# A change to a kernel

A Trainium2 kernel in raw Bass. Each change is traced through the code before it is run; then its result is given, and at the end why.

## The inputs

From the reference program:

~~~python
kernel_name = 'mk_metaformer_d1_conv_nchw128_r2_fd9990'
~~~

The reference program's inputs, by name, type and shape:

~~~text
x: float32 [16, 64, 36, 100]
L0_conv_w_d: float32 [64, 64, 1, 9]
L0_conv_w_u: float32 [64, 64, 1, 9]
L0_conv_w_r: float32 [64, 64, 9, 1]
L0_conv_w_l: float32 [64, 64, 9, 1]
L0_ffn_router_w: float32 [64, 8]
L0_ffn_router_b: float32 [8]
L0_ffn_expert_w: float32 [8, 64, 64]
L0_ffn_expert_b: float32 [8, 64]
~~~

## The kernel

This version passes the check below.

~~~python
from contextlib import ExitStack
import concourse.bass as bass
from concourse import mybir
F32 = mybir.dt.float32
F32R = mybir.dt.float32r
ALU = mybir.AluOpType
ACT = mybir.ActivationFunctionType
AX = mybir.AxisListType
def metaformer_kernel(nc, x, w_d, w_u, w_r, w_l, router_w, router_b, expert_w, expert_b, out):
    B, C, H, W = x.shape
    TAPS = w_d.shape[-1]
    E = expert_w.shape[0]
    P = 2 * C
    HP, WP = H // 2, W // 2
    SH = TAPS // 2 + 1
    SHIFTS = [0, -1, 1, -2, 2]
    TAPE = TAPS + 1
    G = 2
    BG = B // G
    REG = B * W
    NV, NH = BG * WP, HP * BG
    CH = 4
    BC = B // CH
    NC = REG // CH
    TN = 128
    TILES = -(-REG // TN)
    TAIL = REG - (TILES - 1) * TN
    NG = TILES * 2
    BIG = 1.0e30
    ctx = ExitStack()
    with ctx:
        def sb(name, shape, dt=F32):
            return ctx.enter_context(nc.sbuf_tensor(name, shape, dt))
        def sem(name):
            return ctx.enter_context(nc.semaphore(name))
        act_buf = sb("act_buf", [P, HP * REG])
        rows = act_buf[:, :].rearrange("p (h b w) -> p h b w", h=H, b=B)
        cols = act_buf[:, :].rearrange("p (j b w) -> p j b w", j=HP, b=B)
        x_in = sb("x_in", [P, 2, B, W])
        parts = sb("parts", [P, 2 * 2 * REG], F32R)
        nwv = SH * P
        vw = parts[:, 0:4 * nwv].rearrange("p (k l s m) -> p k l s m", k=2, l=2, s=SH)
        NPAD = BG * (WP + 2)
        carry = parts[:, 4 * nwv:4 * nwv + 2 * G * NPAD].rearrange("p (l g b w) -> p l g b w", l=2, g=G, b=BG)
        tok = parts[:, :].rearrange("p (s l n) -> p s l n", s=2, l=2)
        NSM = NG * E
        scratch = sb("scratch", [P, 2 * E * P + 6 * NSM])
        raw_w = scratch[:, 0:4 * C * TAPS].rearrange("p (k n) -> p k n", k=4)
        tape = act_buf[:, (HP * REG - 4 * C * TAPE):].rearrange("p (k t c) -> p k t c", k=4, t=TAPE)
        new_row = scratch[:, 0:2 * 2 * G * NV].rearrange("p (a q g n) -> p a q g n", a=2, q=2, g=G)
        sm = scratch[:, 2 * E * P:].rearrange("p (k n e) -> p k n e", k=6, e=E)
        logit, hit, first = (sm[:, k] for k in range(3))
        gate = [sm[:, 3], sm[:, 4]]
        logit_row = scratch[:, 2 * E * P:2 * E * P + NSM].rearrange("p (t n) -> p t n", n=2 * E)
        late = sb("late", [P, SH * 2 * P])
        hw = late[:, 0:2 * nwv].rearrange("p (k s m) -> p k s m", k=2, s=SH)
        more = sb("more", [P, E * P])
        x_parts = sb("x_parts", [P, 2, 2, NC], F32R)
        sq_parts = parts[:, 2 * 2 * REG - 2 * 2 * NC:].rearrange("p (b l n) -> p b l n", b=2, l=2)
        gated = [scratch[:, 0:E * P], scratch[:, E * P:2 * E * P], late[:, 0:E * P], more[:, :]]
        gated = [g.rearrange("p (e m) -> p e m", e=E) for g in gated]
        early = act_buf[:, (HP - 8) * REG:(HP - 8) * REG + 3 * 4 * NC].rearrange("p (k b n) -> p k b n", k=3, b=4)
        kbuf = sb("kbuf", [P, G, HP, BG])
        sq = sb("sq", [P, 2, NC])
        lnv = sb("lnv", [P, 2, NC])
        rstd = sb("rstd", [P, 2, NC])
        ident = sb("ident", [P, P])
        mean_w = sb("mean_w", [P, P])
        center_w = sb("center_w", [P, P])
        mean_r = sb("mean_r", [P, P], F32R)
        center_r = sb("center_r", [P, P], F32R)
        eps_c = sb("eps_c", [P, 3])
        rank_w = sb("rank_w", [P, NG, E])
        ew = sb("ew", [P, E * C + E])
        eb = sb("eb", [P, E * C + E])
        em = sb("em", [P, 2, E * C], F32R)
        rm = sb("rm", [P, 2, 2, E], F32R)
        best = sb("best", [P, 3, NG])
        twin = [ctx.enter_context(nc.psum_tensor(f"twin{i}", [P, 2, 512], F32)) for i in range(4)]
        banks = [twin[i // 2][:, i % 2] for i in range(8)]
        CONV = [0, 1]
        CEN, VAR = [2, 3], [4, 5]
        TLN = [4, 5]
        LOG, SUM = 6, 7
        PREP = [6, 7]
        FILL_D, FILL_V = [0, 1, 2, 3], [4, 5, 7, 4]
        ACT_TILES = (2, 4, 5, 6, 7, 8, 9, 10)
        TERMS = [(0, 0), (0, 1), (1, 0)]
        LAG = 2
        SEQ = 2 * TILES
        QUAD = 4
        GROUPS = -(-TILES // QUAD)
        def act_gates(j, p):
            return len(ACT_TILES) * j + sum(a <= p for a in ACT_TILES)
        def stage_of(k):
            k = k % SEQ
            return k % 4 if k < SEQ - 6 else (k - (SEQ - 6)) % 3
        def stage(slot, p):
            return gated[stage_of(TILES * slot + p)]
        def stage_age(slot, p):
            k = TILES * slot + p
            return next(d for d in range(1, SEQ) if stage_of(k - d) == stage_of(k))
        def later(n):
            return not isinstance(n, int) or n > 0
        SMN = 17
        GAP_STEP = 8
        EX_STEP = 12
        STEP_AT = [(7, 0), (7, 1), (7, 2), (8, 0), (8, 1), (8, 2), (9, 0), (9, 1), (9, 2), (10, 0), (10, 1), (10, 2),
                   (11, 0), (11, 1), (11, 2), (12, 0), (12, 1)]
        LOGITS_AT = (4, 5, 5, 6)
        EXP_TILE = STEP_AT[GAP_STEP - 1][0] + 1
        s_wraw_v = sem("s_wraw_v")
        s_wraw_h = sem("s_wraw_h")
        s_eraw = sem("s_eraw")
        s_x = [sem("s_x0"), sem("s_x1")]
        s_id0 = sem("s_id0")
        s_id = sem("s_id")
        s_cst = sem("s_cst")
        s_tape0 = sem("s_tape0")
        s_tape = sem("s_tape")
        s_wt = sem("s_wt")
        s_wh = sem("s_wh")
        s_wv = sem("s_wv")
        s_cmean = sem("s_cmean")
        s_em = sem("s_em")
        s_cr = sem("s_cr")
        s_xp = sem("s_xp")
        s_sqa = sem("s_sqa")
        s_sqb = sem("s_sqb")
        s_d = sem("s_d")
        s_sq = sem("s_sq")
        s_v = sem("s_v")
        s_ln = sem("s_ln")
        s_r = sem("s_r")
        s_xn = sem("s_xn")
        s_h = [sem(f"s_h{g}") for g in range(G)]
        s_l = [sem(f"s_l{g}") for g in range(G)]
        s_mm = [sem(f"s_mm{g}") for g in range(G)]
        s_new = [sem(f"s_new{g}") for g in range(G)]
        s_trv = sem("s_trv")
        s_tra = sem("s_tra")
        s_k = [sem(f"s_k{g}") for g in range(G)]
        s_hm = [sem(f"s_hm{g}") for g in range(G)]
        s_cb = [sem(f"s_cb{g}") for g in range(G)]
        s_t = sem("s_t")
        s_d2 = sem("s_d2")
        s_sq2 = sem("s_sq2")
        s_v2 = sem("s_v2")
        s_ln2 = sem("s_ln2")
        s_r2 = sem("s_r2")
        s_xn2 = sem("s_xn2")
        s_th = sem("s_th")
        s_tl = sem("s_tl")
        s_lt = sem("s_lt")
        s_sm = sem("s_sm")
        s_ex = sem("s_ex")
        s_p = sem("s_p")
        s_g = sem("s_g")
        s_ga = sem("s_ga")
        s_ps = sem("s_ps")
        s_y = sem("s_y")
        s_o = sem("s_o")
        s_out = sem("s_out")
        block = ctx.enter_context(nc.Block())
        def pair_view(dram, j, q):
            return dram.rearrange("b c (j q) w -> q j c b w", q=2)[q, j]
        def load_conv(engine, k, w):
            for q in range(2):
                engine.dma_start(raw_w[q * C:(q + 1) * C, k], w.rearrange("o i a b -> o (i a b)")).then_inc(s_wraw_v if k < 2 else s_wraw_h, 16)
        @block.sync
        def _(sp):
            def load(j, slot):
                for q in range(2):
                    sp.dma_start(x_in[q * C:(q + 1) * C, slot], pair_view(x, j, q)).then_inc(s_x[slot], 16)
            load(0, 0)
            load(1, 1)
            load_conv(sp, 2, w_r)
            load_conv(sp, 3, w_l)
            for q in range(2):
                half = slice(q * C, (q + 1) * C)
                sp.dma_start(ew[half, 0:E * C].rearrange("p (e c) -> p e c", e=E),
                              expert_w.rearrange("e d c -> d e c")).then_inc(s_eraw, 16)
                sp.dma_start(ew[half, E * C:], router_w).then_inc(s_eraw, 16)
            sp.dma_start(eb[:, 0:E * C],
                          expert_b.rearrange("(o e) c -> o (e c)", o=1).broadcast_to([P, E * C])).then_inc(s_eraw, 16)
            sp.dma_start(eb[:, E * C:], router_b.rearrange("(o e) -> o e", o=1).broadcast_to([P, E])).then_inc(s_eraw, 16)
            with sp.Fori(1, HP // 2) as i:
                for slot in range(2):
                    sp.wait_ge(s_d, 2 * CH * i - CH + CH * slot)
                    load(2 * i + slot, slot)
            for slot in range(2):
                sp.wait_ge(s_d, CH * (HP - 1 + slot))
                load(slot, slot)
            def store(j):
                sp.wait_ge(s_o, 2 + GROUPS * (j + 1))
                for q in range(2):
                    sp.dma_start(pair_view(out, j, q), cols[q * C:(q + 1) * C, j]).then_inc(s_out, 16)
            def reload(j, slot):
                sp.wait_ge(s_t, CH * (j - 1))
                load(j, slot)
            reload(2, 0)
            with sp.Fori(0, HP // 2 - 2) as i:
                for slot in range(2):
                    reload(2 * i + slot + 3, 1 - slot)
                    store(2 * i + slot)
            reload(HP - 1, 1)
            for j in range(HP - 4, HP):
                store(j)
            sp.wait_ge(s_out, HP * 32)
        @block.gpsimd
        def _(pool):
            nc.gpsimd.memset(ident[:, :], 0.0).then_inc(s_id0, 1)
            pool.wait_ge(s_id0, 1)
            nc.gpsimd.affine_select(out=ident[:, :], in_=ident[:, :], compare_op=ALU.not_equal, fill=1.0,
                                    base=0, pattern=[[-1, P]], channel_multiplier=1).then_inc(s_id, 1)
            zero = eps_c[:, 2:3]
            def split_x(slot, c, n, b):
                m = n - 2 * CH
                src = x_in[:, slot, c * BC:(c + 1) * BC].rearrange("p b w -> p (b w)")
                pool.wait_ge(s_d, n - 1)
                nc.gpsimd.tensor_tensor(x_parts[:, b, 0], src, zero.to_broadcast([P, NC]), ALU.add).then_inc(s_xp, 1)
                pool.wait_ge(s_xp, 2 * m + 1)
                nc.gpsimd.tensor_tensor(x_parts[:, b, 1], src, x_parts[:, b, 0].bitcast(F32), ALU.subtract).then_inc(s_xp, 1)
            with pool.Fori(1, HP // 2) as i:
                for slot in range(2):
                    pool.wait_ge(s_x[slot], 32 * (i + 1))
                    for c in range(CH):
                        split_x(slot, c, CH * (2 * i + slot) + c, c % 2)
            def residual(j, slot, c):
                t = cols[:, j, c * BC:(c + 1) * BC]
                nc.gpsimd.tensor_tensor(t, t, x_in[:, slot, c * BC:(c + 1) * BC], ALU.add).then_inc(s_t, 1)
            def pair_sums(j, slot, p):
                pool.wait_ge(s_g, TILES * j + p + 1)
                if p in ACT_TILES:
                    pool.wait_ge(s_ga, act_gates(j, p))
                buf = stage(slot, p)
                nc.gpsimd.tensor_tensor(buf[:, 0:4], buf[:, 0:4], buf[:, 4:8], ALU.add).then_inc(s_ps, 1)
            def region(j, slot, ahead, visit):
                for p in range(TILES):
                    if ahead is not None and p in (6, 8, 10, 12):
                        if p == 6:
                            pool.wait_ge(s_x[slot], 32 * (HP // 2 + visit))
                        residual(ahead, slot, p // 2 - 3)
                    if j is not None:
                        pair_sums(j, slot, p)
            for g in range(G):
                pool.wait_ge(s_cb[g], 2 * W - 2)
            region(None, 0, 0, 1)
            region(None, 1, 1, 1)
            region(0, 0, 2, 2)
            with pool.Fori(1, HP // 2 - 1) as i:
                region(2 * i - 1, 1, 2 * i + 1, i + 1)
                region(2 * i, 0, 2 * i + 2, i + 2)
            region(HP - 3, 1, HP - 1, HP // 2)
            region(HP - 2, 0, None, None)
            region(HP - 1, 1, None, None)
        NCST = 4 + E + 3 + 1
        @block.scalar
        def _(act):
            load_conv(act, 0, w_d)
            load_conv(act, 1, w_u)
            nc.scalar.preload_act_table_set("natural_log_exp_and_others")
            def square(n, b):
                act.wait_ge(s_d, n + 1)
                for dst in (sq_parts[:, b, 0], sq[:, b]):
                    act.activation(dst, banks[CEN[b]][:, 0:NC], ACT.Square).then_inc(s_sqa, 1)
            def inv_std(n, b):
                act.wait_ge(s_v, n + 1)
                act.wait_ge(s_xn, n + 1)
                act.activation(lnv[:, b], banks[VAR[b]][:, 0:NC], ACT.Ln, bias=eps_c[:, 0:1]).then_inc(s_ln, 1)
                act.wait_ge(s_ln, n + 1)
                act.activation(rstd[:, b], lnv[:, b], ACT.Exp, scale=-0.5).then_inc(s_r, 1)
            act.wait_ge(s_cst, NCST)
            for k in range(2 * CH + 2):
                if k < 2 * CH:
                    act.wait_ge(s_d, k + 1)
                    act.activation(early[:, 0, k % 4], banks[k % 4][:, 0:NC], ACT.Square).then_inc(s_sq, 1)
                if k >= 2:
                    act.wait_ge(s_v, k - 1)
                    if k >= 6:
                        act.wait_ge(s_xn, k - 3)
                    act.activation(early[:, 1, (k - 2) % 4], banks[4 + (k - 2) % 4][:, 0:NC], ACT.Ln,
                                   bias=eps_c[:, 0:1]).then_inc(s_ln, 1)
                    act.wait_ge(s_ln, k - 1)
                    act.activation(early[:, 2, (k - 2) % 4], early[:, 1, (k - 2) % 4], ACT.Exp,
                                   scale=-0.5).then_inc(s_r, 1)
            for n in range(8):
                k = n // 2
                act.wait_ge(s_wt, n + 1)
                lo, hi = (0, 4) if n % 2 == 0 else (4, SH)
                dst = vw[:, k, 0, lo:hi] if k < 2 else hw[:, k - 2, lo:hi]
                act.activation(dst, banks[n][:, 0:(hi - lo) * P].rearrange("p (s m) -> p s m", m=P),
                               ACT.Copy).then_inc(s_wh, 1)
            act.wait_ge(s_xn, 2 + 2 * CH)
            for g in range(G):
                act.activation(carry[:, 0, g, :, 1:WP + 1],
                               rows[:, 0, g * BG:(g + 1) * BG], ACT.Copy).then_inc(s_h[g], 1)
            def down_round(t, g):
                act.wait_ge(s_new[g], t)
                act.activation(carry[:, 0, g, :, 1:WP + 1],
                               rows[:, t, g * BG:(g + 1) * BG], ACT.Copy).then_inc(s_h[g], 1)
            def down_pair(i, norm):
                for m in range(CH):
                    if norm:
                        square(CH * (i + 2) + m, m % 2)
                    down_round(2 * i + 1 + m // G, m % G)
                    if norm:
                        inv_std(CH * (i + 2) + m, m % 2)
            with act.Fori(0, (HP - 2) // 2) as i:
                for u in range(2):
                    down_pair(2 * i + u, True)
            down_pair(HP - 2, False)
            for g in range(G):
                down_round(H - 1, g)
            def round_row(t, par, q):
                for g in range(G):
                    act.wait_ge(s_new[g], t)
                    act.activation(carry[:, 0, g, :, 1:WP + 1],
                                   new_row[:, par, q, g].rearrange("p (b w) -> p b w", b=BG), ACT.Copy).then_inc(s_h[g], 1)
            def move_cross(j, par):
                for g in range(G):
                    for q in range(2):
                        dst = cols[q * C:(q + 1) * C, j, g * BG:(g + 1) * BG].rearrange("p b (w a) -> p b w a", a=2)[:, :, :, 1 - q]
                        src = new_row[(1 - q) * C:(2 - q) * C, par, q, g].rearrange("p (b w) -> p b w", b=BG)
                        act.activation(dst, src, ACT.Copy).then_inc(s_tra, 1)
            round_row(H, 1, 0)
            act.wait_ge(s_trv, G)
            move_cross(HP - 1, 1)
            with act.Fori(0, (HP - 2) // 2) as i:
                for par in range(2):
                    t = 4 * i + 2 * par + H + 1
                    round_row(t, par, 1)
                    round_row(t + 1, par, 0)
                    move_cross(HP - 2 - par - 2 * i, par)
            round_row(2 * H - 3, 0, 1)
            for g in range(G):
                act.wait_ge(s_new[g], 2 * H - 2)
            move_cross(0, 0)
            def copy_back(u, w):
                for g in range(G):
                    act.wait_ge(s_k[g], u + 1)
                    act.activation(cols[:, :, g * BG:(g + 1) * BG, w], kbuf[:, g], ACT.Copy).then_inc(s_cb[g], 1)
            with act.Fori(1, W) as u:
                copy_back(u, u)
            with act.Fori(W, 2 * W - 2) as u:
                w = u * -1 + (2 * W - 2)
                copy_back(u, w)
            def norm_square(j, c, bank=None):
                act.wait_ge(s_d2, CH * j + c + 1)
                src = banks[TLN[c % 2] if bank is None else bank]
                act.activation(sq[:, c % 2], src[:, 0:NC], ACT.Square).then_inc(s_sq2, 1)
            def norm_std(j, c, bank=None):
                n = CH * j + c
                src = banks[TLN[1 - c % 2] if bank is None else bank]
                act.wait_ge(s_v2, n + 1)
                act.activation(lnv[:, c % 2], src[:, 0:NC], ACT.Ln, bias=eps_c[:, 1:2]).then_inc(s_ln2, 1)
                act.wait_ge(s_ln2, n + 1)
                act.activation(rstd[:, c % 2], lnv[:, c % 2], ACT.Exp, scale=-0.5).then_inc(s_r2, 1)
            def first_part(j, slot, c, bank=None):
                xn = banks[TLN[c % 2] if bank is None else bank]
                act.wait_ge(s_xn2, CH * j + c + 1)
                if c == 0 and later(j - 1):
                    act.wait_ge(s_p, TILES * (j - 1))
                act.activation(tok[:, slot, 0, c * NC:(c + 1) * NC], xn[:, 0:NC], ACT.Identity, bias=1.0).then_inc(s_th, 1)
            def exponential(j):
                act.wait_ge(s_sm, SMN * j + GAP_STEP)
                act.activation(best[:, 1], best[:, 0], ACT.Exp).then_inc(s_ex, 1)
            def gate_odd(j, slot, p):
                n = TILES * j + p
                act.wait_ge(s_sm, SMN * (j + 1))
                if later(n - stage_age(slot, p) + 1):
                    act.wait_ge(s_y, n - stage_age(slot, p) + 1)
                act.wait_ge(s_p, n + 1)
                for e in range(E):
                    last = act.activation(stage(slot, p)[:, e, C:P], twin[(TILES * slot + p) % 2][:, 1, e * C:(e + 1) * C],
                                          ACT.Copy, scale=gate[slot][:, 2 * p + 1, e:e + 1])
                last.then_inc(s_ga, 1)
            def region(j, slot, now, ahead):
                for p in range(TILES):
                    if now is not None and p == EXP_TILE:
                        exponential(now)
                    if now is not None and j is not None:
                        if p in (0, 2, 4):
                            first_part(now, 1 - slot, p // 2 + 1)
                        if p in (0, 2):
                            norm_square(now, p // 2 + 2)
                        if p in (1, 3):
                            norm_std(now, (p + 3) // 2)
                    if ahead is not None:
                        if p == 9:
                            norm_square(ahead, 0)
                        if p == 10:
                            norm_std(ahead, 0)
                        if p == 11:
                            first_part(ahead, slot, 0)
                            norm_square(ahead, 1)
                        if p == 12:
                            norm_std(ahead, 1)
                    if j is not None and p in ACT_TILES:
                        gate_odd(j, slot, p)
            norm_square(0, 0, FILL_D[0])
            for c in range(CH):
                if c < CH - 1:
                    norm_square(0, c + 1, FILL_D[c + 1])
                if c >= 2:
                    act.wait_ge(s_xn2, c - 1)
                norm_std(0, c, FILL_V[c])
                first_part(0, 0, c, FILL_D[c])
            region(None, 1, 0, 1)
            region(0, 0, 1, 2)
            with act.Fori(1, HP // 2 - 1) as i:
                region(2 * i - 1, 1, 2 * i, 2 * i + 1)
                region(2 * i, 0, 2 * i + 1, 2 * i + 2)
            region(HP - 3, 1, HP - 2, HP - 1)
            region(HP - 2, 0, HP - 1, None)
            region(HP - 1, 1, None, None)
        @block.vector
        def _(dve):
            nc.vector.memset(best[:, :, :], 0.0).then_inc(s_xn, 2)
            for edge in (0, WP + 1):
                for k in range(2):
                    nc.vector.memset(carry[:, k, :, :, edge].bitcast(F32), 0.0).then_inc(s_tape0, 1)
            for q in range(2):
                nc.vector.memset(tape[q * C:(q + 1) * C, :, (1 - q) * TAPS], 0.0).then_inc(s_tape0, 1)
            nc.vector.memset(lnv[:, 0, 0:1], 0.0).then_inc(s_o, 2)
            nc.vector.memset(lnv[:, 0, 1:2], 0.0).then_inc(s_tra, 1)
            for g in range(G):
                nc.vector.memset(lnv[:, 1, g:g + 1], 0.0).then_inc(s_cb[g], 1)
            for q in range(2):
                for a in range(2):
                    nc.vector.memset(mean_w[q * C:(q + 1) * C, a * C:(a + 1) * C],
                                     1.0 / C if a == q else 0.0).then_inc(s_cst, 1)
            for e in range(E):
                nc.vector.memset(rank_w[:, :, e], float(E - e)).then_inc(s_cst, 1)
            nc.vector.memset(eps_c[:, 0:1], 1.0e-6).then_inc(s_cst, 1)
            nc.vector.memset(eps_c[:, 1:2], 1.0e-5).then_inc(s_cst, 1)
            nc.vector.memset(eps_c[:, 2:3], 0.0).then_inc(s_cst, 1)
            dve.wait_ge(s_id, 1)
            dve.wait_ge(s_cst, 4)
            nc.vector.tensor_tensor(center_w[:, :], ident[:, :], mean_w[:, :], ALU.subtract).then_inc(s_cst, 1)
            dve.wait_ge(s_wraw_v, 4 * 16)
            dve.wait_ge(s_tape0, 6)
            def space_taps(k):
                for q in range(2):
                    nc.vector.tensor_copy(tape[q * C:(q + 1) * C, k, q:q + TAPS],
                                          raw_w[q * C:(q + 1) * C, k].rearrange("p (c t) -> p t c", t=TAPS)).then_inc(s_tape, 1)
            space_taps(0)
            space_taps(1)
            dve.wait_ge(s_cst, NCST)
            nc.vector.tensor_copy(mean_r[:, :], mean_w[:, :]).then_inc(s_cr, 1)
            nc.vector.tensor_copy(center_r[:, :], center_w[:, :]).then_inc(s_cr, 1)
            def normalise_rows(n, b, j, c, centred=None, inv=None):
                if centred is None:
                    centred, inv = banks[CEN[b]][:, 0:NC], rstd[:, b]
                dve.wait_ge(s_r, n + 1)
                for q in range(2):
                    for a in range(2):
                        half = slice(q * C, (q + 1) * C)
                        src = centred[half].rearrange("p (b w a) -> p b w a", b=BC, a=2)[:, :, :, a]
                        scl = inv[half].rearrange("p (b w a) -> p b w a", b=BC, a=2)[:, :, :, a]
                        last = nc.vector.tensor_tensor(rows[a * C:(a + 1) * C, 2 * j + q, c * BC:(c + 1) * BC],
                                                       src, scl, ALU.mult)
                last.then_inc(s_xn, 1)
            for k in range(2 * CH):
                normalise_rows(k, k % 4, k // CH, k % CH, banks[k % 4][:, 0:NC], early[:, 2, k % 4])
            dve.wait_ge(s_wraw_h, 4 * 16)
            space_taps(2)
            space_taps(3)
            for n in range(4):
                lo, hi = (0, 4) if n % 2 == 0 else (4, SH)
                dve.wait_ge(s_wh, n + 1)
                nc.vector.tensor_tensor(vw[:, n // 2, 1, lo:hi], banks[n][:, 0:(hi - lo) * P].rearrange("p (s m) -> p s m", m=P),
                                        vw[:, n // 2, 0, lo:hi].bitcast(F32), ALU.subtract).then_inc(s_wv, 1)
            for g in range(G):
                dve.wait_ge(s_h[g], 1)
                nc.vector.tensor_tensor(carry[:, 1, g, :, 1:WP + 1], rows[:, 0, g * BG:(g + 1) * BG],
                                        carry[:, 0, g, :, 1:WP + 1].bitcast(F32),
                                        ALU.subtract).then_inc(s_l[g], 1)
            dve.wait_ge(s_cmean, 1)
            dve.wait_ge(s_eraw, 6 * 16)
            nc.vector.tensor_tensor(ew[:, 0:E * C], ew[:, 0:E * C], banks[PREP[0]][:, 0:E * C], ALU.subtract).then_inc(s_em, 1)
            nc.vector.tensor_tensor(ew[:, E * C:], ew[:, E * C:], banks[PREP[1]][:, 0:E], ALU.subtract).then_inc(s_em, 1)
            dve.wait_ge(s_em, 2)
            nc.vector.scalar_tensor_tensor(ew[:, :], eb[:, :], 1.0 / C, ew[:, :], ALU.mult, ALU.add).then_inc(s_em, 1)
            dve.wait_ge(s_em, 3)
            nc.vector.tensor_copy(em[:, 0], ew[:, 0:E * C]).then_inc(s_em, 1)
            nc.vector.memset(rm[:, :, :, :].bitcast(F32), 0.0).then_inc(s_em, 1)
            dve.wait_ge(s_em, 5)
            for q in range(2):
                half = slice(q * C, (q + 1) * C)
                nc.vector.tensor_copy(rm[half, 0, q], ew[half, E * C:]).then_inc(s_em, 1)
            nc.vector.tensor_tensor(em[:, 1], ew[:, 0:E * C], em[:, 0].bitcast(F32), ALU.subtract).then_inc(s_em, 1)
            dve.wait_ge(s_em, 7)
            for q in range(2):
                half = slice(q * C, (q + 1) * C)
                nc.vector.tensor_tensor(rm[half, 1, q], ew[half, E * C:], rm[half, 0, q].bitcast(F32), ALU.subtract).then_inc(s_em, 1)
            def down_step(t, g, between):
                row = rows[:, t, g * BG:(g + 1) * BG]
                conv = banks[CONV[g]][:, 0:NV].rearrange("p (b w) -> p b w", b=BG)
                dve.wait_ge(s_mm[g], t)
                nc.vector.scalar_tensor_tensor(row, conv, 0.0, row, ALU.max, ALU.add).then_inc(s_new[g], 1)
                between()
                dve.wait_ge(s_h[g], t + 1)
                nc.vector.tensor_tensor(carry[:, 1, g, :, 1:WP + 1], row,
                                        carry[:, 0, g, :, 1:WP + 1].bitcast(F32), ALU.subtract).then_inc(s_l[g], 1)
            def down_pair(i, before, norm):
                for m in range(CH):
                    def between():
                        if norm:
                            n = CH * i + m + 1
                            dve.wait_ge(s_sqa, 2 * n)
                            nc.vector.tensor_tensor(sq_parts[:, m % 2, 1], sq[:, m % 2],
                                                    sq_parts[:, m % 2, 0].bitcast(F32), ALU.subtract).then_inc(s_sqb, 1)
                        if m == 0 and before:
                            normalise_rows(CH * (i + 1) + CH - 1, 1, i + 1, CH - 1)
                        if m > 0 and norm:
                            normalise_rows(CH * (i + 2) + m - 1, (m - 1) % 2, i + 2, m - 1)
                    down_step(2 * i + 1 + m // G, m % G, between)
            down_pair(0, False, True)
            down_pair(1, True, True)
            with dve.Fori(1, (HP - 2) // 2) as i:
                for u in range(2):
                    down_pair(2 * i + u, True, True)
            down_pair(HP - 2, True, False)
            for g in range(G):
                down_step(H - 1, g, lambda: None)
            def up_step(t, h, par, q):
                for g in range(G):
                    row = rows[:, h, g * BG:(g + 1) * BG].rearrange("p b w -> p (b w)")
                    dve.wait_ge(s_mm[g], t)
                    nc.vector.scalar_tensor_tensor(new_row[:, par, q, g], banks[CONV[g]][:, 0:NV], 0.0, row,
                                                   ALU.max, ALU.add).then_inc(s_new[g], 1)
                    dve.wait_ge(s_h[g], t + 1)
                    nc.vector.tensor_tensor(carry[:, 1, g, :, 1:WP + 1],
                                            new_row[:, par, q, g].rearrange("p (b w) -> p b w", b=BG),
                                            carry[:, 0, g, :, 1:WP + 1].bitcast(F32), ALU.subtract).then_inc(s_l[g], 1)
            def move_same(j, par):
                for g in range(G):
                    for q in range(2):
                        half = slice(q * C, (q + 1) * C)
                        dst = cols[half, j, g * BG:(g + 1) * BG].rearrange("p b (w a) -> p b w a", a=2)[:, :, :, q]
                        src = new_row[half, par, q, g].rearrange("p (b w) -> p b w", b=BG)
                        nc.vector.tensor_copy(dst, src).then_inc(s_trv, 1)
            PM = 2 * G
            for g in range(G):
                nc.vector.tensor_copy(new_row[:, 1, 1, g].rearrange("p (b w) -> p b w", b=BG),
                                      rows[:, H - 1, g * BG:(g + 1) * BG]).then_inc(s_trv, 1)
            up_step(H, H - 2, 1, 0)
            dve.wait_ge(s_trv, G)
            move_same(HP - 1, 1)
            with dve.Fori(0, (HP - 2) // 2) as i:
                h_odd = [i * -4 + (H - 3 - 2 * par) for par in range(2)]
                h_even = [i * -4 + (H - 4 - 2 * par) for par in range(2)]
                for par in range(2):
                    t = 4 * i + 2 * par + H + 1
                    if par == 1:
                        dve.wait_ge(s_tra, PM * (2 * i + 1) + 1)
                    else:
                        dve.wait_ge(s_tra, PM * 2 * i + 1)
                    up_step(t, h_odd[par], par, 1)
                    up_step(t + 1, h_even[par], par, 0)
                    move_same(HP - 2 - par - 2 * i, par)
            dve.wait_ge(s_tra, PM * (HP - 2) + 1)
            up_step(2 * H - 3, 1, 0, 1)
            for g in range(G):
                nc.vector.tensor_copy(new_row[:, 0, 0, g].rearrange("p (b w) -> p b w", b=BG),
                                      rows[:, 0, g * BG:(g + 1) * BG]).then_inc(s_new[g], 1)
            for g in range(G):
                dve.wait_ge(s_new[g], 2 * H - 2)
            move_same(0, 0)
            dve.wait_ge(s_tra, PM * HP + 1)
            dve.wait_ge(s_trv, G + PM * HP)
            for g in range(G):
                nc.vector.tensor_copy(kbuf[:, g], cols[:, :, g * BG:(g + 1) * BG, 0]).then_inc(s_k[g], 1)
            def col_step(u, w):
                for g in range(G):
                    dve.wait_ge(s_hm[g], u)
                    dve.wait_ge(s_cb[g], u)
                    nc.vector.scalar_tensor_tensor(kbuf[:, g], banks[CONV[g]][:, 0:NH].rearrange("p (j b) -> p j b", j=HP), 0.0,
                                                   cols[:, :, g * BG:(g + 1) * BG, w], ALU.max, ALU.add).then_inc(s_k[g], 1)
            with dve.Fori(1, W) as u:
                col_step(u, u)
            with dve.Fori(W, 2 * W - 2) as u:
                w = u * -1 + (2 * W - 2)
                col_step(u, w)
            def flat(j):
                return cols[:, j].rearrange("p b w -> p (b w)")
            def normalise(j, c, bank=None):
                n = CH * j + c
                xn = banks[TLN[c % 2] if bank is None else bank][:, 0:NC]
                dve.wait_ge(s_r2, n + 1)
                nc.vector.tensor_tensor(xn, xn, rstd[:, c % 2], ALU.mult).then_inc(s_xn2, 1)
            def second_part(j, slot, c, bank=None):
                xn = banks[TLN[c % 2] if bank is None else bank]
                dve.wait_ge(s_th, CH * j + c + 1)
                span = slice(c * NC, (c + 1) * NC)
                nc.vector.scalar_tensor_tensor(tok[:, slot, 1, span], xn[:, 0:NC], 1.0, tok[:, slot, 0, span].bitcast(F32),
                                               ALU.add, ALU.subtract).then_inc(s_tl, 1)
            def spread(v):
                return v.unsqueeze(2).to_broadcast([P, NG, E])
            gap, ex, inv = (best[:, k] for k in range(3))
            work = banks[LOG][:, 0:2 * NSM].rearrange("p (k n e) -> p k n e", k=2, e=E)
            small = banks[LOG][:, 2 * NSM:2 * NSM + 3 * NG].rearrange("p (k n) -> p k n", k=3)
            m1, idx, den = (small[:, k] for k in range(3))
            def softmax_steps(j, slot):
                v = nc.vector
                return [
                    lambda: v.tensor_reduce(logit_row, banks[LOG][:, 0:2 * NSM].rearrange("p (t l n) -> p t n l", l=2, n=2 * E), AX.X, ALU.add),
                    lambda: v.tensor_reduce(m1, logit, AX.X, ALU.max),
                    lambda: v.tensor_tensor(work[:, 0], logit, spread(m1), ALU.subtract),
                    lambda: v.scalar_tensor_tensor(hit, work[:, 0], 0.0, rank_w[:, :, :], ALU.is_equal, ALU.mult),
                    lambda: v.tensor_reduce(idx, hit, AX.X, ALU.max),
                    lambda: v.tensor_tensor(first, rank_w[:, :, :], spread(idx), ALU.is_equal),
                    lambda: v.scalar_tensor_tensor(work[:, 1], first, -BIG, work[:, 0], ALU.mult, ALU.add),
                    lambda: v.tensor_reduce(gap, work[:, 1], AX.X, ALU.max),
                    lambda: v.tensor_tensor(work[:, 1], work[:, 1], spread(gap), ALU.subtract),
                    lambda: v.scalar_tensor_tensor(hit, work[:, 1], 0.0, rank_w[:, :, :], ALU.is_equal, ALU.mult),
                    lambda: v.tensor_reduce(idx, hit, AX.X, ALU.max),
                    lambda: v.tensor_tensor(work[:, 0], rank_w[:, :, :], spread(idx), ALU.is_equal),
                    lambda: v.tensor_scalar(den, ex, 1.0, None, ALU.add),
                    lambda: v.reciprocal(inv, den),
                    lambda: v.tensor_tensor(work[:, 1], work[:, 0], spread(ex), ALU.mult),
                    lambda: v.tensor_tensor(work[:, 0], work[:, 1], first, ALU.add),
                    lambda: v.tensor_tensor(gate[slot], work[:, 0], spread(inv), ALU.mult),
                ]
            def softmax(j, slot, at):
                steps = softmax_steps(j, slot)
                for k in range(SMN):
                    if STEP_AT[k] == at:
                        if k == 0:
                            dve.wait_ge(s_lt, j + 1)
                        elif k == EX_STEP:
                            dve.wait_ge(s_ex, j + 1)
                        if k > 0:
                            dve.wait_ge(s_sm, SMN * j + k)
                        steps[k]().then_inc(s_sm, 1)
            def gate_tile(j, slot, p):
                n = TILES * j + p
                if p == 0:
                    dve.wait_ge(s_sm, SMN * (j + 1))
                if later(n - stage_age(slot, p) + 1):
                    dve.wait_ge(s_y, n - stage_age(slot, p) + 1)
                dve.wait_ge(s_p, n + 1)
                qs = 1 if p in ACT_TILES else 2
                src = twin[(TILES * slot + p) % 2][:, 0:qs].rearrange("p q (e c) -> p q e c", e=E)
                scl = gate[slot][:, 2 * p:2 * p + qs].unsqueeze(3).to_broadcast([P, qs, E, C])
                dst = stage(slot, p)[:, :, 0:qs * C].rearrange("p e (q c) -> p q e c", q=qs)
                nc.vector.tensor_tensor(dst, src, scl, ALU.mult).then_inc(s_g, 1)
            def add_out(j, g):
                lo, hi = g * QUAD, min((g + 1) * QUAD, TILES)
                width, off = (QUAD * TN, 0) if hi < TILES else (TAIL, TN - TAIL)
                dst = flat(j)[:, lo * TN:lo * TN + width]
                dve.wait_ge(s_y, TILES * j + hi)
                nc.vector.tensor_tensor(dst, banks[SUM][:, off:off + width], dst, ALU.add).then_inc(s_o, 1)
            def add_behind(j, p):
                for g in range(GROUPS):
                    end = min((g + 1) * QUAD, TILES) - 1 + LAG
                    if end == p:
                        add_out(j, g)
                    elif end == TILES + p and later(j):
                        add_out(j - 1, g)
            def region(j, slot, now, ahead):
                for p in range(TILES):
                    if now is not None and j is not None and p in (0, 2, 4):
                        normalise(now, p // 2 + 1)
                    if ahead is not None and p == 11:
                        normalise(ahead, 0)
                    for part in range(3):
                        if j is not None:
                            if part == 2:
                                add_behind(j, p)
                            elif part == 0:
                                gate_tile(j, slot, p)
                        if now is not None:
                            softmax(now, 1 - slot, (p, part))
                    if now is not None and j is not None and p in (0, 2, 4):
                        second_part(now, 1 - slot, p // 2 + 1)
                    if ahead is not None and p == 11:
                        second_part(ahead, slot, 0)
            for c in range(CH):
                normalise(0, c, FILL_D[c])
                second_part(0, 0, c, FILL_D[c])
            region(None, 1, 0, 1)
            region(0, 0, 1, 2)
            with dve.Fori(1, HP // 2 - 1) as i:
                region(2 * i - 1, 1, 2 * i, 2 * i + 1)
                region(2 * i, 0, 2 * i + 1, 2 * i + 2)
            region(HP - 3, 1, HP - 2, HP - 1)
            region(HP - 2, 0, HP - 1, None)
            region(HP - 1, 1, None, None)
            for g in range(GROUPS):
                if min((g + 1) * QUAD, TILES) - 1 + LAG >= TILES:
                    add_out(HP - 1, g)
        @block.tensor
        def _(pe):
            mm = nc.tensor.matmul
            def center(n, b):
                pe.wait_ge(s_xn, n + 1)
                pe.wait_ge(s_xp, 2 * (n - 2 * CH + 1))
                for l in range(2):
                    last = mm(banks[CEN[b]][:, 0:NC], center_r[:, :], x_parts[:, b, l], start=l == 0, stop=l == 1)
                last.then_inc(s_d, 1)
            def variance(n, b):
                pe.wait_ge(s_sqb, n - 2 * CH + 1)
                for l in range(2):
                    last = mm(banks[VAR[b]][:, 0:NC], mean_r[:, :], sq_parts[:, b, l], start=l == 0, stop=l == 1)
                last.then_inc(s_v, 1)
            pe.wait_ge(s_id, 1)
            pe.wait_ge(s_cst, NCST)
            for k in range(2 * CH + 1):
                if k < 2 * CH:
                    if k % CH == 0:
                        pe.wait_ge(s_x[k // CH], 32)
                    if k >= 4:
                        pe.wait_ge(s_xn, k - 1)
                    c = k % CH
                    mm(banks[k % 4][:, 0:NC], center_w[:, :],
                       x_in[:, k // CH, c * BC:(c + 1) * BC].rearrange("p b w -> p (b w)"),
                       start=True, stop=True).then_inc(s_d, 1)
                if k >= 1:
                    pe.wait_ge(s_sq, k)
                    mm(banks[4 + (k - 1) % 4][:, 0:NC], mean_w[:, :], early[:, 0, (k - 1) % 4],
                       start=True, stop=True).then_inc(s_v, 1)
            pe.wait_ge(s_xn, 2 + 2 * CH)
            for n in range(8):
                k = n // 2
                shifts = list(enumerate(SHIFTS))[0:4] if n % 2 == 0 else list(enumerate(SHIFTS))[4:SH]
                pe.wait_ge(s_tape, 2 * k + 2)
                for si, s in shifts:
                    t = 2 * s + TAPS // 2
                    taps = tape[:, k, t:t + 2].rearrange("p a c -> p (a c)")
                    last = nc.tensor.transpose(banks[n][:, (si % 4) * P:(si % 4 + 1) * P], taps, ident[:, :])
                last.then_inc(s_wt, 1)
            pe.wait_ge(s_eraw, 6 * 16)
            pe.wait_ge(s_wh, 8)
            pe.wait_ge(s_wv, 4)
            mm(banks[PREP[0]][:, 0:E * C], mean_w[:, :], ew[:, 0:E * C], start=True, stop=True)
            mm(banks[PREP[1]][:, 0:E], mean_w[:, :], ew[:, E * C:], start=True, stop=True).then_inc(s_cmean, 1)
            def row_step(t, k, g, middle=lambda: None):
                acc = banks[CONV[g]][:, 0:NV].rearrange("p (b w) -> p b w", b=BG)
                def taps(wpart, cpart, first, final):
                    for si, s in enumerate(SHIFTS):
                        lo, hi = (max(0, -s), min(WP, WP - s)) if abs(s) != 1 else (0, WP)
                        last = mm(acc[:, :, lo:hi], vw[:, k, wpart, si], carry[:, cpart, g, :, lo + s + 1:hi + s + 1],
                                  start=first and si == 0, stop=final and si == SH - 1)
                    return last
                pe.wait_ge(s_h[g], t)
                taps(0, 0, True, False)
                taps(1, 0, False, False)
                middle()
                pe.wait_ge(s_l[g], t)
                taps(0, 1, False, True).then_inc(s_mm[g], 1)
            def down_pair(i, before, norm):
                for m in range(CH):
                    n = CH * (i + 2) + m
                    def middle():
                        if m > 0 and norm or m == 0 and before:
                            variance(n - 1, (m - 1) % 2)
                    row_step(2 * i + 1 + m // G, 0, m % G, middle)
                    if norm:
                        center(n, m % 2)
            pe.wait_ge(s_cr, 2)
            down_pair(0, False, True)
            down_pair(1, True, True)
            with pe.Fori(2, HP - 2) as i:
                down_pair(i, True, True)
            down_pair(HP - 2, True, False)
            for g in range(G):
                row_step(H - 1, 0, g)
            with pe.Fori(H, 2 * H - 2) as t:
                for g in range(G):
                    row_step(t, 1, g)
            def col_step(u, k):
                for g in range(G):
                    pe.wait_ge(s_k[g], u)
                    for si, s in enumerate(SHIFTS):
                        lo, hi = max(0, -s), min(HP, HP - s)
                        last = mm(banks[CONV[g]][:, lo * BG:hi * BG], hw[:, k, si],
                                  kbuf[:, g, lo + s:hi + s].rearrange("p j b -> p (j b)"),
                                  start=si == 0, stop=si == SH - 1)
                    last.then_inc(s_hm[g], 1)
            with pe.Fori(1, W) as u:
                col_step(u, 0)
            with pe.Fori(W, 2 * W - 2) as u:
                col_step(u, 1)
            def center_tokens(j, c, bank=None):
                n = CH * j + c
                pe.wait_ge(s_t, n + 1)
                if bank is None:
                    pe.wait_ge(s_ln2, n)
                dst = banks[TLN[c % 2] if bank is None else bank]
                mm(dst[:, 0:NC], center_w[:, :], cols[:, j, c * BC:(c + 1) * BC].rearrange("p b w -> p (b w)"),
                   start=True, stop=True).then_inc(s_d2, 1)
            def variance_tokens(j, c, bank=None):
                n = CH * j + c
                pe.wait_ge(s_sq2, n + 1)
                if bank is None:
                    pe.wait_ge(s_tl, n)
                dst = banks[TLN[1 - c % 2] if bank is None else bank]
                mm(dst[:, 0:NC], mean_w[:, :], sq[:, c % 2], start=True, stop=True).then_inc(s_v2, 1)
            def tile_lo(p):
                return min(p * TN, REG - TN)
            def logits(j, slot, c):
                pe.wait_ge(s_tl, CH * j + c + 1)
                if c == 0 and later(j):
                    pe.wait_ge(s_sm, SMN * j)
                for p in range(TILES):
                    if c * NC < tile_lo(p) + TN <= (c + 1) * NC:
                        for l in range(2):
                            last = mm(banks[LOG][:, 4 * E * p:4 * E * (p + 1)], tok[:, slot, l, tile_lo(p):tile_lo(p) + TN],
                                      rm[:, :, :, :].rearrange("p l q e -> p (l q e)"), start=l == 0, stop=l == 1)
                if c == CH - 1:
                    last.then_inc(s_lt, 1)
            def experts(j, slot, p):
                n, span = TILES * j + p, slice(tile_lo(p), tile_lo(p) + TN)
                if later(n - 1):
                    pe.wait_ge(s_g, n - 1)
                if p >= 2:
                    if p - 2 in ACT_TILES:
                        pe.wait_ge(s_ga, act_gates(j, p - 2))
                elif later(j) and TILES + p - 2 in ACT_TILES:
                    pe.wait_ge(s_ga, act_gates(j - 1, TILES + p - 2))
                for k, (l, b) in enumerate(TERMS):
                    for q in range(2):
                        half = slice(q * C, (q + 1) * C)
                        last = mm(twin[(TILES * slot + p) % 2][:, q, 0:E * C], tok[half, slot, l, span], em[half, b],
                                  start=k == 0, stop=k == len(TERMS) - 1)
                last.then_inc(s_p, 1)
            def sum_experts(j, slot, p):
                n = TILES * j + p
                pe.wait_ge(s_ps, n + 1)
                if p % QUAD == 0:
                    pe.wait_ge(s_o, GROUPS * j + p // QUAD + 2)
                at = (p % QUAD) * TN
                for e in range(E // 2):
                    last = mm(banks[SUM][:, at:at + TN], stage(slot, p)[:, e], ident[:, :],
                              start=e == 0, stop=e == E // 2 - 1, is_transpose=True)
                last.then_inc(s_y, 1)
            def region(j, slot, now, ahead):
                for p in range(TILES):
                    if j is not None:
                        experts(j, slot, p)
                    if now is not None:
                        if j is not None and p in (1, 3):
                            variance_tokens(now, (p + 3) // 2)
                        if j is not None and p in (0, 2):
                            center_tokens(now, p // 2 + 2)
                        for c in range(CH):
                            if p == LOGITS_AT[c]:
                                logits(now, 1 - slot, c)
                    if ahead is not None:
                        if p == 9:
                            center_tokens(ahead, 0)
                        if p in (10, 12):
                            variance_tokens(ahead, p // 2 - 5)
                        if p == 11:
                            center_tokens(ahead, 1)
                    if j is not None:
                        if p >= LAG:
                            sum_experts(j, slot, p - LAG)
                        elif later(j):
                            sum_experts(j - 1, 1 - slot, TILES + p - LAG)
            pe.wait_ge(s_em, 10)
            center_tokens(0, 0, FILL_D[0])
            for c in range(CH):
                if c < CH - 1:
                    center_tokens(0, c + 1, FILL_D[c + 1])
                if c == CH - 1:
                    pe.wait_ge(s_ln2, 1)
                variance_tokens(0, c, FILL_V[c])
            region(None, 1, 0, 1)
            region(0, 0, 1, 2)
            with pe.Fori(1, HP // 2 - 1) as i:
                region(2 * i - 1, 1, 2 * i, 2 * i + 1)
                region(2 * i, 0, 2 * i + 1, 2 * i + 2)
            region(HP - 3, 1, HP - 2, HP - 1)
            region(HP - 2, 0, HP - 1, None)
            region(HP - 1, 1, None, None)
            for p in range(TILES - LAG, TILES):
                sum_experts(HP - 1, 1, p)
_INS = ['x', 'L0_conv_w_d', 'L0_conv_w_u', 'L0_conv_w_r', 'L0_conv_w_l',
        'L0_ffn_router_w', 'L0_ffn_router_b', 'L0_ffn_expert_w', 'L0_ffn_expert_b']
def kernel(**inputs):
    import numpy as np
    import concourse.bacc as bacc
    from concourse.bass_utils import run_bass_kernel_spmd
    nc = bacc.Bacc("TRN2", target_bir_lowering=False, num_devices=1)
    arrays, args = {}, []
    for name in _INS:
        a = np.ascontiguousarray(inputs[name])
        arrays[name] = a
        args.append(nc.dram_tensor(name, a.shape, mybir.dt.from_np(a.dtype), kind="ExternalInput").ap())
    shape = arrays['x'].shape
    args.append(nc.dram_tensor("result", shape, F32, kind="ExternalOutput").ap())
    metaformer_kernel(nc, *args)
    r = run_bass_kernel_spmd(nc, [arrays], core_ids=[0])
    return r.results[0]["result"]
~~~

## The check

Each version is built for the chip and then run in the instruction-level simulator with its race detector on. The run must end, and the outputs must be finite and agree with the reference within bounds. A version can fail by a data race, a semaphore race, a deadlock, NaN or inf, wrong values, a read of memory that it has not written, or a refusal by the build. The simulator fills memory that was never written with NaN and refuses most reads of bytes that still belong to an earlier tile.

## Change 1, to the kernel above

~~~diff
--- before.py
+++ after.py
@@ -845,6 +845,8 @@
                             variance_tokens(now, (p + 3) // 2)
                         if j is not None and p in (0, 2):
                             center_tokens(now, p // 2 + 2)
+                        if j is None and p >= 3:
+                            idle_turns(4)
                         for c in range(CH):
                             if p == LOGITS_AT[c]:
                                 logits(now, 1 - slot, c)
@@ -860,9 +862,14 @@
                             sum_experts(j, slot, p - LAG)
                         elif later(j):
                             sum_experts(j - 1, 1 - slot, TILES + p - LAG)
+            def idle_turns(n):
+                for _ in range(2 * n):
+                    mm(banks[SUM][:, 0:P], mean_r[:, :], center_r[:, :], start=True, stop=True)
             pe.wait_ge(s_em, 10)
+            idle_turns(6)
             center_tokens(0, 0, FILL_D[0])
             for c in range(CH):
+                idle_turns(4)
                 if c < CH - 1:
                     center_tokens(0, c + 1, FILL_D[c + 1])
                 if c == CH - 1:
~~~

### Trace

1. Hunks in order.
 - Hunk 1, `region` on the tensor queue: `if j is None and p >= 3: idle_turns(4)`. It runs only in `region(None, 1, 0, 1)`, before the logits of tile p.
 - Hunk 2a: new helper `idle_turns(n)`, which issues 2n matmuls `mm(banks[SUM][:, 0:P], mean_r, center_r, start=True, stop=True)`. SUM = 7, so it writes bank 7, columns 0 to 127, all partitions. There is no wait and no increment.
 - Hunk 2b: `idle_turns(6)` after `pe.wait_ge(s_em, 10)`, giving 12 matmuls.
 - Hunk 2c: `idle_turns(4)` at the head of each c in the fill loop, giving 8 matmuls for each of c = 0..3.

2. Name and operands. `idle_turns` is defined after `def region`, but before the first call of `region`, so the closure finds it. `mean_r` and `center_r` are [128,128] F32R tiles in SBUF, written by the vector queue with `s_cr`; this queue ran `pe.wait_ge(s_cr, 2)` before `down_pair`. Both operands have the same dtype, and the output is 128 fp32 columns, 512 bytes, inside one bank. The operands are legal and written.

3. Who used bank 7 before hunk 2b? The early loop put variances in `banks[4 + (k - 1) % 4]`, transpose n = 7 used `banks[7]`, and `PREP[1]` is 7. The transposes were read by the scalar queue before `s_wh` 8, which this queue waited for. The early Ln reads precede those copies on the scalar queue, and they feed the `s_xn` 2 + 2*CH wait. `PREP[1]` is read by the subtract that raises `s_em` to 2. Counting `s_em`: 2 subtracts, 1 combine, copy and memset make 5, two copies and a subtract make 8, two more make 10. The wait for 10 covers that read, so `idle_turns(6)` meets no open reader.

4. Does bank 7 have another user in the fill? `FILL_D, FILL_V = [0, 1, 2, 3], [4, 5, 7, 4]`. FILL_V[2] is 7: `variance_tokens(0, 2, 7)` writes `banks[7][:, 0:NC]` with `.then_inc(s_v2, 1)`, and the scalar queue's `norm_std(0, 2, 7)` reads it with Ln after `s_v2 >= 3`.

5. Fill loop by trip on the tensor queue.
 - c = 0: 8 idle matmuls on bank 7, `center_tokens(0, 1)` to bank 1, variance to bank 4. Bank 7 has no reader.
 - c = 1: idle on bank 7, center to bank 2, variance to bank 5. No reader yet.
 - c = 2: idle on bank 7, center to bank 3, variance to bank 7, after which `s_v2` is 3. The idle writes precede the variance on the same queue; the Trainium skill's tensor engine page states that matmuls start and complete in program order, so this overwrite is in the right order.
 - c = 3: `idle_turns(4)` comes first, directly behind the variance of c = 2. The condition `if c < CH - 1` is false, and `pe.wait_ge(s_ln2, 1)` stands after the idle matmuls.

6. Is anything holding the c = 3 idle matmuls until the Ln of c = 2 has read bank 7? That needs `s_ln2 >= 3`, or something raised after it. The last waits on the tensor queue before them are `s_sq2 >= 3` in `variance_tokens(0, 2)` and `s_t` for center 3. On the scalar queue, `norm_square(0, 2)` raises `s_sq2` to 3 in trip 1, before `norm_std(0, 2)`. The later Ln of c = 2 is therefore not covered. Moreover the Ln starts only after `s_v2` reaches 3, at which moment the idle matmuls are already free to run. Nothing orders the read of bank 7 with eight writes to its columns 0 to 127. The PSUM page calls a TensorE write beside a ScalarE read of one bank and quadrant a collision that returns wrong data.

7. Values, as a side effect: mean times center is about zero, so a late Ln would see roughly eps in 128 columns. That would be wrong numbers, but only behind the unordered access.

8. Hunk 1. At p = 3 the queue has passed `s_sq2 >= 4` and `s_ln2 >= 1`. The square for c = 3 is issued on the scalar queue in trip c = 2 before Ln 2, so p = 3 is not ordered against that Ln either. From p = 5 on, the logits of c = 2 have waited for `s_tl >= 3`, which follows Ln 2. `sum_experts` first writes bank 7 in `region(0, 0, 1, 2)`, later on the same queue, so its sums are safe.

9. Ranking: the build has no visible objection, and there is no new wait that could deadlock. The first fault met is the c = 3 idle write to bank 7 against the Ln read of the variance of chunk 2, unordered on every schedule. The forecast is a data race; wrong values would come second.

Verdict before the run: it fails with a data race (chance of passing: 3 in 100).

### Result

The version failed with a data race.

~~~text
PsumBankConflict: PSUM bank conflict (core 0): Activation READ(twin3) and the earlier PE WRITE(twin3) both use PSUM bank 7, partitions 0-31, and nothing orders them: the earlier instruction is PE instruction #4385 and engine Activation is only synchronized with PE instructions through #4377.
Prior Instruction I-4397 :  PE Matmult out=[dt.float32@twin3_set+512:[[1024, 128], [1, 128]]] in=[dt.float32r@center_r_set:[[128, 128], [1, 128]], dt.float32r@mean_r_set:[[128, 128], [1, 128]]] start_tensor_calc=True stop_tensor_calc=True tile_size=(128, 128) tile_position=(0, 0) 
Current Instruction I-1202 : ACT Activation wait:S[s_v2]>=3 out=[dt.float32@lnv_set:[[800, 128], [1, 400]]] in=[dt.float32@twin3_set+512:[[1024, 128], [1, 400]], dt.float32@eps_c_set+1:[[3, 128], [1, 1]], 1, 0] func=ActivationFunctionType.Ln  update:S[s_ln2]++1
~~~

## Trying a fix

Steps 5 and 6 found it: PE #4378 to #4385 are the eight idle writes at `c = 3`, unordered with I-1202, the Ln of chunk 2. The repair raises the wait to `s_ln2 >= 3` and puts it before them, which also covers step 8's tile 3.

~~~diff
--- before.py
+++ after.py
@@ -870,9 +870,9 @@
             center_tokens(0, 0, FILL_D[0])
             for c in range(CH):
+                if c == CH - 1:
+                    pe.wait_ge(s_ln2, CH - 1)
                 idle_turns(4)
                 if c < CH - 1:
                     center_tokens(0, c + 1, FILL_D[c + 1])
-                if c == CH - 1:
-                    pe.wait_ge(s_ln2, 1)
                 variance_tokens(0, c, FILL_V[c])
             region(None, 1, 0, 1)
~~~

The third `s_ln2` increment comes from the Ln that reads bank 7, so all later idle writes follow it. That Ln needs only `s_v2` 3, `s_d2` 4 and `s_xn2` 1, none of which depends on the last variance, so no cycle appears. The fourth increment follows that variance, hence the wait, and the old bank 4 guard stays covered. The main risk is an unseen bank 7 user; none is found before `sum_experts`. Chance of passing: 95 in 100.

The patched version passed the check.

The run confirms that `pe.wait_ge(s_ln2, CH - 1)` cures the race; the patched version was not run on a chip. All idle matmuls stay, but trip 3's can no longer run before the chunk 2 Ln, and `variance_tokens(0, 3, 4)` loses its overlap with it. Bank 6 was free for the fill. "needs only" is false: `first_part(0, 1)`, earlier on that queue, waits for `s_xn2` 2. No run tested the `region` hunk alone.

## Why change 1 failed

The Trainium skill's PSUM page gives the deciding rule: a TensorE write beside a ScalarE read in one bank and quadrant is a hardware error with wrong data. On a chip the Ln can read wrong data when the two overlap; an early idle write also replaces 128 of the 400 variance columns.

Before the change the next bank 7 writer was `sum_experts` in `region(0, 0, 1, 2)`, behind logits that waited for `s_tl >= 4`.

The trace in hindsight. Step 6 decided the case, and it holds.

Step 8 is false in "From p = 5 on, the logits of c = 2 have waited". At p = 5 the idle matmuls stand before the logits, with only `s_tl >= 1` met at p = 4. That count needs `first_part` of chunk 0, which precedes the chunk 2 Ln. In the failing version the cover starts at p = 6, so p = 3, 4 and 5 were all open.

These openings are real by the code, though the run stopped before reporting them. In the patched version the wait in trip 3 stands earlier on the same queue and closes all three.

To carry over. When filler matmuls are added to a PSUM bank called by one name, look up every other list that maps to the same bank number, and check that every access by another engine to that bank and quadrant is ordered before or after each filler. An earlier count of the right semaphore need not cover the last reader.
